# A change to a kernel

A Trainium2 kernel in raw Bass. Each change is traced through the code before it is run; then its result is given, and at the end why.

## The inputs

From the reference program:

~~~python
kernel_name = 'mk_prb_d1_jaxref_r8_f14b0e'
~~~

The reference program's inputs, by name, type and shape:

~~~text
L0_attn_x: float32 [1, 2048, 128]
L0_attn_proj_w: float32 [2, 128, 512]
L0_attn_proj_b: float32 [2, 512]
L0_attn_reto_w: float32 [2, 128, 128]
L0_attn_reto_b: float32 [2, 128]
L0_attn_ln1_g: float32 [2, 128]
L0_attn_ln1_b: float32 [2, 128]
L0_attn_ln2_g: float32 [2, 128]
L0_attn_ln2_b: float32 [2, 128]
L0_attn_ffn1_w: float32 [2, 128, 512]
L0_attn_ffn1_b: float32 [2, 512]
L0_attn_ffn2_w: float32 [2, 512, 128]
L0_attn_ffn2_b: float32 [2, 128]
L0_attn_lnf_g: float32 [128]
L0_attn_lnf_b: float32 [128]
L0_ffn_gate_w: float32 [8, 128]
L0_ffn_gate_b: float32 [8]
L0_ffn_w1: float32 [8, 256, 128]
L0_ffn_b1: float32 [8, 256]
L0_ffn_w2: float32 [8, 128, 256]
L0_ffn_b2: float32 [8, 128]
L0_ffn_w3: float32 [8, 256, 128]
L0_ffn_b3: float32 [8, 256]
L0_ffn_sw1: float32 [512, 128]
L0_ffn_sb1: float32 [512]
L0_ffn_sw2: float32 [128, 512]
L0_ffn_sb2: float32 [128]
L0_ffn_sw3: float32 [512, 128]
L0_ffn_sb3: float32 [512]
~~~

## The kernel

This version passes the check below. Parts that the changes do not touch are left out, as marked.

~~~python
from contextlib import ExitStack
import numpy as np
import concourse.bass as bass
from concourse import mybir
F32 = mybir.dt.float32
F32R = mybir.dt.float32r
ALU = mybir.AluOpType
ACT = mybir.ActivationFunctionType
AX_X = mybir.AxisListType.X
P = 128
N_TOK = 2048
NT = 4
MT = NT * P
MACROS = N_TOK // MT
LAYERS = 2
HEADS = 16
HD = P // HEADS
GROUPS = 4
GH = HEADS // GROUPS
GP = P // GROUPS
FFN = 4
# ... lines 22 to 25 left out
PER_LAYER = [("ln1_g", 1), ("ln1_b", 1), ("ln2_g", 1), ("ln2_b", 1), ("bq", 1), ("bk", 1), ("bx", 1),
             ("ffn1_b", FFN), ("bv", P), ("reto_b", P), ("ffn2_b", P)]
SMALL = ([("ident", P), ("causal", P), ("decay_q", P), ("decay_k", P), ("same_head", P), ("decay_chunk", 1),
          ("head_mask", GH), ("before", EXPERTS * EXPERTS), ("gate_b", EXPERTS), ("gate_w", EXPERTS),
          ("b1", UNITS * KB), ("b3", UNITS * KB), ("lnf_g", P), ("lnf_b", P), ("sb2", P)]
         + [(f"{n}_{l}", w) for l in range(LAYERS) for n, w in PER_LAYER])
LAYER_W = [("proj", 4 * P), ("reto", P), ("ffn1", FFN * P), ("ffn2", FFN * P)]
def columns(fields):
    at, where = 0, {}
    for name, width in fields:
        where[name] = (at, at + width)
# ... lines 37 to 63 stand in the diff
        self.before, self.total = [], []
        for steps in PHASES:
            at, n = {}, 0
            for step in steps:
                at[step] = n
                n += self.of(step)
            self.before.append(at)
# ... lines 71 to 79 stand in the diff
    def wait_all_before(self, eng, t, step):
# ... lines 81 to 92 stand in the diff
        self.ready.wait(eng, t, step, j + 1)
# ... lines 94 to 100 stand in the diff
        numbers = [(self.number(t, step, j), step, j, 0) for step, j in uses]
        if free is not None:
            numbers.append((self.number(t, *free) - 2, *free, 1))
        for number, step, j, earlier in sorted(numbers, key=lambda x: x[0]):
            last[number % 2] = (step, j, earlier)
        for step, j, earlier in last.values():
            bank, n = self.taken(t, step, j)
            n = n - earlier
            if t is not None or n > 0:
                eng.wait_ge(self.done[bank], n)
def retention_moe(nc, x, small, layer_w, w1, w3, w2, b2, select_c, out):
# ... lines 112 to 115 left out
    with ExitStack() as ctx:
# ... lines 117 to 120 left out
        def sem(name):
            return ctx.enter_context(nc.semaphore(name))
        small_s = sb("small_s", [P, n_small])
        layer_s = sb("layer_s", [P, LAYERS, n_layer])
# ... lines 125 to 130 left out
        pool_carrier = sb("pool_carrier", [P, 3 * len(STEPS)])
        dve_carrier = sb("dve_carrier", [P, len(STEPS)])
        x_in = sb("x_in", [P, NT, P])
        xn_next = sb("xn_next", [P, NT, P])
# ... lines 135 to 137 left out
        acc_next = sb("acc_next", [P, NT, P])
# ... lines 139 to 150 left out
        exps_sum = sb("exps_sum", [P, NT])
        chosen_sum = sb("chosen_sum", [P, NT])
        scale = sb("scale", [P, NT])
        res = sb("res", [P, NT, P])
# ... lines 155 to 157 left out
        acc = sb("acc", [P, NT, P])
        stats = sb("stats", [P, NT, 6])
        mean_var = sb("mean_var", [P, NT, 2])
        var_eps = sb("var_eps", [P, NT])
        rstd = sb("rstd", [P, NT])
        normed = sb("normed", [P, NT, P])
        hT = sb("hT", [P, MT])
        qT = sb("qT", [P, NT, P])
        q_hi, q_lo, k_hi, k_lo = [sb(n, [P, MT], F32R) for n in ("q_hi", "q_lo", "k_hi", "k_lo")]
        select = sb("select", [P, 4, GROUPS, P], F32R)
        k_stack = sb("k_stack", [P, GROUPS, MT], F32R)
        q_stack = sb("q_stack", [P, GROUPS, NT, GH, P], F32R)
        kT = sb("kT", [P, NT, P])
        k_tok = sb("k_tok", [P, NT, P])
        v_tok = sb("v_tok", [P, NT, P])
        v_heads = sb("v_heads", [P, NT, GROUPS, GH * GP])
        gateT = sb("gateT", [P, MT])
        retT = sb("retT", [P, MT])
        scores = sb("scores", [P, 2, GH, P])
        chunk_kv = sb("chunk_kv", [P, NT, P])
        state = sb("state", [P, LAYERS, NT, P])
# ... lines 179 to 181 left out
        out_s = sb("out_s", [P, NT, P])
        shared_p = psum("shared_p", [P, 2, MT])
        scores_p = psum("scores_p", [P, 2, MT])
        ret_p = psum("ret_p", [P, MT])
        up_p = psum("up_p", [P, 2, MT])
        down_p = psum("down_p", [P, MT])
        def col(name, l=None):
            a, b = where[name if l is None else f"{name}_{l}"]
            return small_s[:, a:b]
        def over(ap, n=NT):
            return ap.unsqueeze(1).broadcast_to([P, n, ap.shape[-1]])
        up_landed = [(gelus[:].rearrange("p a n -> p (a n)"), (0, slice(0, EXPERTS))),
                     (hidden[:].rearrange("p a k n -> p (a k n)"), (1, slice(0, EXPERTS))),
                     (scores[:].rearrange("p a j n -> p (a j n)")[:, 0:2 * P * KB], (0, slice(EXPERTS, UNITS))),
                     (scores[:].rearrange("p a j n -> p (a j n)")[:, 2 * P * KB:], (1, slice(EXPERTS, UNITS)))]
        select_landed = [b[:].rearrange("p i n -> p (i n)") for b in (kT, qT, k_tok, v_tok)]
        def up_part(parts, where):
            n, units = where
            return parts[:, n, units].rearrange("p u c -> p (u c)")
        def weight(name, l):
            a, b = where_w[name]
            return layer_s[:, l, a:b]
        def tiles(ap):
            return ap.rearrange("p (i n) -> p i n", i=NT)
        def tile_of(ap, i):
            return ap[:, i * P:(i + 1) * P]
        s_small, s_layer, s_w2, s_b2 = [sem(f"{n}_loaded") for n in ("small", "layer_w", "w2", "b2")]
        s_up = [sem(f"up_piece_{n}_loaded") for n in range(4)]
        s_x = sem("x_loaded")
        s_select_loaded = sem("select_loaded")
        s_select = sem("select_ready")
        s_up_hi = sem("up_hi_ready")
        s_up_lo = sem("up_lo_ready")
        s_filled = sem("constants_filled")
        s_out_bias = sem("out_bias_ready")
        s_stored = sem("out_stored")
        x_biased_ready = Count(sem("x_biased_ready"), {"next_norm": 1})
        var_next_ready = Count(sem("var_next_ready"), {"next_norm": 1})
        rstd_next_ready = Count(sem("rstd_next_ready"), {"next_norm": 1})
        xn_next_ready = Count(sem("xn_next_ready"), {"next_norm": 1})
# ... lines 222 to 243 stand in the diff
        hidden_ready = Count(sem("hidden_ready"), {"moe": 1}, credit=2)
# ... lines 245 to 251 stand in the diff
            for step in NEXT:
                step_of(None, step)
            weights_parts()
            with eng.Fori(0, MACROS - 1) as t:
                for step in STEPS:
                    step_of(t, step)
            for step in LAST_STEPS:
                step_of(MACROS - 1, step)
        block = ctx.enter_context(nc.Block())
        @block.sync
        def _(sp):
            sp.dma_start(x_in[:], x_v[0, :, :, :]).then_inc(s_x, 16)
            sp.dma_start(layer_s[:], layer_w).then_inc(s_layer, 16)
            for piece, (to, (n, units)) in enumerate(up_landed):
                sp.dma_start(to, (w1, w3)[n][:, units, :].rearrange("p u c -> p (u c)")).then_inc(s_up[piece], 16)
            sp.dma_start(w2_s[:], w2).then_inc(s_w2, 16)
            def step_of(t, step):
                if step[0] == "load" and t is not None:
                    xn_next_ready.wait_all_before(sp, t, step)
                    x_biased_ready.wait_all_before(sp, t, step)
                    sp.dma_start(x_in[:], x_v[t + 1, :, :, :]).then_inc(s_x, 16)
                if step[0] == "finish":
                    out_ready.wait(sp, t, step, 1)
                    sp.dma_start(out_v[t, :, :, :], out_s[:]).then_inc(s_stored, 16)
            run(sp, step_of)
            sp.wait_ge(s_stored, 16 * (MACROS + 1))
        @block.gpsimd
        def _(pool):
            pool.memset(minus_half[:], -0.5).then_inc(s_filled, 1)
            pool.memset(state[:], 0.0).then_inc(state_ready.sem, 1)
            pool.memset(v_heads[:], 0.0).then_inc(s_filled, 1)
            pool.wait_ge(s_small, 16)
            pool.tensor_tensor(out_bias[:], col("lnf_b"), col("sb2"), ALU.add).then_inc(s_out_bias, 1)
            pool.wait_ge(s_filled, 2)
            pool.wait_ge(s_out_bias, 1)
            def carry_wait(step, n=0):
                c = 3 * STEPS.index(step) + n
                pool.tensor_tensor(pool_carrier[:, c:c + 1], minus_half[:, 0:1], minus_half[:, 0:1], ALU.mult)
            def inverse_std(var_eps, done, to):
                pool.tensor_tensor(to[:], var_eps[:], minus_half[:], ALU.pow).then_inc(done.sem, 1)
# ... lines 292 to 306 stand in the diff
                elif kind == "norm":
                    l, w = step[1:]
                    var_ready.wait(pool, t, step, 1)
# ... lines 310 to 317 stand in the diff
                    l = step[1]
                    hi_ready.wait(pool, t, step, 1)
                    pool.tensor_tensor(k_lo[:], kT[:].rearrange("p i n -> p (i n)"), k_hi[:].bitcast(F32),
                                       ALU.subtract).then_inc(k_lo_ready.sem, 1)
                    shared.wait_taken(pool, t, (step, 3))
                    carry_wait(step)
                    for i in range(NT):
                        own = v_heads[:, i].rearrange("p g (b e) -> p g b e", e=HD)[:, :, 0:GH * GH:GH + 1, :]
                        ins = pool.tensor_copy(own, v_tok[:, i].rearrange("p (g j e) -> p g j e", g=GROUPS, e=HD))
                    ins.then_inc(v_heads_ready.sem, 1)
            run(pool, step_of)
        @block.scalar
        def _(act):
            act.dma_start(small_s[:], small).then_inc(s_small, 16)
            for part, landed in enumerate(select_landed):
# ... lines 333 to 335 left out
            act.activation(silus[:, 0, 0:1], col("ident")[:, 0:1], ACT.Silu).then_inc(silu_ready.sem, 1)
            def take(t, step, j, to, func=ACT.Copy, **more):
                shared.wait_product(act, t, step, j)
                bank = shared.bank(t, step, j)
                return act.activation(to, shared_p[0:to.shape[0], bank, :], func, **more).then_inc(shared.done[bank], 1)
            def step_of(t, step):
                kind = step[0]
                if kind == "begin":
                    down_ready.wait_all_before(act, t, step)
                    act.activation(xnT_hi[:], xnT_next[:], ACT.Copy).then_inc(xnT_ready.sem, 1)
                elif kind == "next_turn":
                    if t is not None:
                        xnT_ready.wait_all_before(act, t, step)
                    take(t, step, 0, xnT_next[:])
                elif kind == "next_gate":
                    shifted_ready.wait(act, t, step, 1)
                    act.activation(exps[:], shifted[:], ACT.Exp).then_inc(exps_ready.sem, 1)
                elif kind == "next_bias":
                    take(t, step, 0, cwT_next[:])
                elif kind == "turn":
                    l, w = step[1:]
                    take(t, step, 0, hT[:], ACT.Identity, scale=col(f"ln{w}_g", l), bias=col(f"ln{w}_b", l))
                elif kind == "project":
                    for n, (whole, hi) in enumerate(((kT, k_hi), (qT, q_hi))):
                        shared.wait_taken(act, t, (step, n))
                        act.activation(hi[:], whole[:].rearrange("p i n -> p (i n)"), ACT.Copy).then_inc(hi_ready.sem, 1)
                    take(t, step, 2, gateT[:], ACT.Silu, bias=col("bx", step[1]))
# ... lines 363 to 374 stand in the diff
                    for f in range(FFN):
                        take(t, step, f, gelus[:, f, :], ACT.Gelu, bias=col("ffn1_b", step[1])[:, f:f + 1])
                elif kind == "moe":
                    u, k = step[1:]
                    w1_ready.wait(act, t, step, 1)
                    hidden_ready.wait(act, t, step, -1)
                    act.activation(silus[:, k, :], up_p[:, 0, :], ACT.Silu,
                                   bias=col("b1")[:, u * KB + k:u * KB + k + 1]).then_inc(silu_ready.sem, 1)
            def weights_parts():
                act.wait_ge(s_select_loaded, 4 * 16)
                for part, landed in enumerate(select_landed):
                    ins = act.activation(select[:, part].rearrange("p g n -> p (g n)"), landed, ACT.Copy)
                ins.then_inc(s_select, 1)
                for n, (landed, where) in enumerate(up_landed):
                    act.wait_ge(s_up[n], 16)
                    act.activation(up_part(up_hi, where), landed, ACT.Copy).then_inc(s_up_hi, 1)
            run(act, step_of, weights_parts)
        @block.vector
        def _(dve):
# ... lines 394 to 399 stand in the diff
                if linked[0] != (phase_of(t), step):
                    linked[:] = [(phase_of(t), step), 0]
                linked[1] += 1
                ins.then_inc(dve_link.sem, 1)
                dve_link.wait(dve, t, step, linked[1])
            def normalise(t, step, rows, stats, mean_var, var_eps, rstd, to, var_done, rstd_done, done):
                for i in range(NT):
                    ins = dve.bn_stats(stats[:, i, :], rows[:, i, :])
                link(t, step, ins)
                c = STEPS.index(step)
                dve.memset(dve_carrier[:, c:c + 1], 0.0)
                for i in range(NT):
                    ins = dve.bn_aggr(mean_var[:, i, :], stats[:, i, :])
                link(t, step, ins)
                dve.tensor_scalar(var_eps[:], mean_var[:, :, 1], EPS, None, ALU.add).then_inc(var_done.sem, 1)
                rstd_done.wait(dve, t, step, 1)
                for i in range(NT):
                    ins = dve.tensor_scalar(to[:, i, :], rows[:, i, :], mean_var[:, i, 0:1], rstd[:, i:i + 1],
                                            ALU.subtract, ALU.mult)
                ins.then_inc(done.sem, 1)
            def product(t, step, j=0):
                shared.wait_product(dve, t, step, j)
                return shared_p[:, shared.bank(t, step, j), :]
            def taken(t, step, j, ins):
                ins.then_inc(shared.done[shared.bank(t, step, j)], 1)
            def gate(t, step):
                p = product(t, step)[:, 0:NT * EXPERTS].rearrange("p (i e) -> p i e", e=EXPERTS)
                if t is not None:
                    begun.wait_all_before(dve, t, step)
                taken(t, step, 0, dve.tensor_tensor(logits[:], p, over(col("gate_b")), ALU.add))
                shared.wait_taken(dve, t, (step, 0))
# ... lines 431 to 438 left out
                link(t, step, dve.tensor_tensor(ties[:].rearrange(flat), ties[:].rearrange(flat), over(col("before")), ALU.mult))
                link(t, step, dve.tensor_tensor(above[:], above[:], ties[:], ALU.add))
                link(t, step, dve.tensor_reduce(rank[:], above[:], AX_X, ALU.add))
                exps_ready.wait(dve, t, step, 1)
                dve.tensor_reduce(exps_sum[:], exps[:], AX_X, ALU.add)
                link(t, step, dve.scalar_tensor_tensor(out=chosen[:], in0=rank[:], scalar=1.5, in1=exps[:],
                                                       op0=ALU.is_lt, op1=ALU.mult))
                link(t, step, dve.tensor_reduce(chosen_sum[:], chosen[:], AX_X, ALU.add))
                link(t, step, dve.scalar_tensor_tensor(out=chosen_sum[:], in0=exps_sum[:], scalar=1e-20, in1=chosen_sum[:],
                                                       op0=ALU.mult, op1=ALU.add))
                link(t, step, dve.reciprocal(scale[:], chosen_sum[:]))
                dve.tensor_tensor(cw_next[:], chosen[:], scale[:].unsqueeze(2).broadcast_to([P, NT, EXPERTS]),
# ... lines 451 to 463 stand in the diff
            def step_of(t, step):
                kind = step[0]
                if kind == "begin":
                    xnT_ready.wait(dve, t, step, 1)
                    dve.tensor_tensor(xnT_lo[:], xnT_next[:], xnT_hi[:].bitcast(F32), ALU.subtract).then_inc(xn_lo_ready.sem, 1)
                elif kind == "next_norm":
                    dve.wait_ge(s_x, 16 if t is None else t * 16 + 32)
                    if t is not None:
                        begun.wait(dve, t, ("begin",), 1)
                    normalise(t, step, x_in, stats_next, mean_var_next, var_eps_next, rstd_next, xn_next,
                              var_next_ready, rstd_next_ready, xn_next_ready)
                elif kind == "next_gate":
                    gate(t, step)
# ... lines 477 to 491 stand in the diff
                        taken(t, step, j, dve.scalar_tensor_tensor(out=to[:], in0=tiles(product(t, step, j)), scalar=col(bias, l),
                                                                   in1=over(col(decay)), op0=ALU.add, op1=ALU.mult))
                    hi_ready.wait(dve, t, step, 2)
# ... lines 495 to 505 stand in the diff
                                                               in1=over(col("same_head")), op0=ALU.mult, op1=ALU.mult))
                    shared.wait_taken(dve, t, (step, 0))
# ... lines 508 to 529 stand in the diff
                    silu_ready.wait(dve, t, step, 1)
                    w3_ready.wait(dve, t, step, 1)
                    b = u * KB + k
                    dve.scalar_tensor_tensor(out=hidden[:, u % 2, k, :], in0=up_p[:, 1, :], scalar=col("b3")[:, b:b + 1],
                                             in1=silus[:, k, :], op0=ALU.add, op1=ALU.mult).then_inc(hidden_ready.sem, 1)
                    if k == 0 and u > 0:
                        add_to_acc(t, step, u - 1)
                elif kind == "moe_end":
                    add_to_acc(t, step, UNITS - 1)
# ... lines 539 to 546 stand in the diff
            def weights_parts():
                dve.wait_ge(s_select, 1)
                for n, (landed, where) in enumerate(up_landed):
                    dve.wait_ge(s_up_hi, n + 1)
                    dve.tensor_tensor(up_part(up_lo, where), landed, up_part(up_hi, where).bitcast(F32), ALU.subtract).then_inc(s_up_lo, 1)
            run(dve, step_of, weights_parts)
        @block.tensor
        def _(pe):
            pe.wait_ge(s_small, 16)
            shared_ready = shared.ready.sem
            def use(t, step, j=0, of=()):
                shared.wait_taken(pe, t, *of, free=(step, j))
                return shared_p[:, shared.bank(t, step, j), :]
            def turn(to, rows):
                for i in range(NT):
                    ins = pe.transpose(tile_of(to, i)[0:rows.shape[2], :], rows[:, i, :], col("ident"))
                ins.then_inc(shared_ready, 1)
            def tokens_product(to, lhs, rhs):
                n = rhs[0].shape[-1]
                for i in range(NT):
                    for b, (left, right) in enumerate(zip(lhs, rhs)):
# ... lines 568 to 594 stand in the diff
                    xn_next_ready.wait(pe, t, ("next_norm",), 1)
                    turn(use(t, step), xn_next)
                elif kind == "next_gate":
                    to = use(t, step, of=[(("next_turn",), 0)])
                    tokens_product(to, [xnT_next], [col("gate_w")]).then_inc(shared_ready, 1)
                elif kind == "next_bias":
                    cw_next_ready.wait(pe, t, ("next_gate",), 1)
                    turn(use(t, step), cw_next)
                elif kind == "next_acc":
                    to = use(t, step, of=[(("next_bias",), 0)])
                    pe.wait_ge(s_b2, 16)
                    tokens_product(to, [cwT_next], [b2_s[:]]).then_inc(shared_ready, 1)
                    if t is None:
                        pe.transpose(down_p[:, 0:P], col("ident"), col("ident")).then_inc(down_ready.sem, 1)
                elif kind == "turn":
                    normed_ready.wait(pe, t, ("norm", *step[1:]), 1)
                    turn(use(t, step), normed)
                elif kind == "project":
                    l = step[1]
                    pe.wait_ge(s_layer, 16)
                    for j, block_of in enumerate((1, 0, 3)):
                        to = use(t, step, j, of=[(("turn", l, 1), 0)])
                        pe.matmul(to, tile_of(weight("proj", l), block_of), hT[:], start=True, stop=True).then_inc(shared_ready, 1)
                    tokens_product(use(t, step, 3), [hT], [tile_of(weight("proj", l), 2)]).then_inc(shared_ready, 1)
                elif kind == "stack":
                    l, g = step[1:]
# ... lines 621 to 647 stand in the diff
                    for f in range(FFN):
                        to = use(t, step, f, of=[(("turn", l, 2), 0)])
                        pe.matmul(to, tile_of(weight("ffn1", l), f), hT[:], start=True, stop=True).then_inc(shared_ready, 1)
                elif kind == "ffn2":
                    l = step[1]
                    to = use(t, step, of=[(("ffn1", l), f) for f in range(FFN)])
                    tokens_product(to, [gelus[:, f, :] for f in range(FFN)],
                                   [tile_of(weight("ffn2", l), f) for f in range(FFN)]).then_inc(shared_ready, 1)
                elif kind == "moe":
                    u, k = step[1:]
                    if (u, k) == (0, 0):
                        xn_lo_ready.wait(pe, t, ("begin",), 1)
# ... lines 660 to 666 left out
                elif kind == "moe_end":
                    down(t, step, UNITS - 1)
            def up(n, u, k):
                parts = ((up_hi, xnT_hi), (up_hi, xnT_lo), (up_lo, xnT_hi))
                for b, (w, xt) in enumerate(parts):
                    ins = pe.matmul(up_p[:, n, :], tile_of(w[:, n, u], k), xt[:], start=(b == 0), stop=(b == len(parts) - 1))
                return ins
            def down(t, step, u):
                if u == 0:
                    pe.wait_ge(s_w2, 16)
                hidden_ready.wait(pe, t, ("moe", u, KB - 1), 1)
                acc_updated.wait(pe, t, step, 0)
# ... lines 679 to 687 left out
def selections():
    s = np.zeros((P, 4, GROUPS, 4, GP), np.float32)
    for part, copies in enumerate(((0, 2), (1, 3), (0, 1), (2, 3))):
        for g in range(GROUPS):
            for c in copies:
                s[np.arange(GP) + g * GP, part, g, c, np.arange(GP)] = 1
    return s.reshape(P, 4, -1)
def laid_out(a):
# ... lines 696 to 701 left out
    f = {
# ... lines 703 to 706 left out
        "head_mask": ((r[:, None] // HD) % GH == np.arange(GH)[None, :]).astype(np.float32),
        "before": rows((e[None, :] < e[:, None]).astype(np.float32)),
# ... lines 709 to 711 left out
        "lnf_g": rows(a["L0_attn_lnf_g"]), "lnf_b": rows(a["L0_attn_lnf_b"]), "sb2": rows(a["L0_ffn_sb2"]),
    }
    for l in range(LAYERS):
# ... lines 715 to 721 left out
    by_in = lambda w: w.reshape(LAYERS, -1, P, w.shape[-1]).transpose(2, 0, 1, 3).reshape(P, LAYERS, -1)
# ... lines 723 to 742 left out
~~~

## The check

Each version is built for the chip and then run in the instruction-level simulator with its race detector on. The run must end, and the outputs must be finite and agree with the reference within bounds. A version can fail by a data race, a semaphore race, a deadlock, NaN or inf, wrong values, a read of memory that it has not written, or a refusal by the build. The simulator fills memory that was never written with NaN and refuses most reads of bytes that still belong to an earlier tile. The race detector takes semaphore waits and drains, with what follows from them, as order. Queue order serves between TensorE's matmuls and transposes, except in the row-tile case below; on another engine it does not order a compute instruction's write after an earlier compute instruction's read, whatever the distance. It also counts as data races, when nothing orders them, two engines on one PSUM bank and 32-partition quadrant, reads included; two matmuls from different row tiles of one tiling mode into one bank and quadrant; and two Pool instructions in which different Q7 cores both read or both write the same 16 partitions, the cores being counted from each operand's start partition. A wait on an engine's compute instruction covers its earlier compute instructions. Most reads of SBUF or PSUM bytes last written under another tensor's name are refused, padding included.

## Change 1, to the kernel above

~~~diff
--- before.py
+++ after.py
@@ -37,27 +37,32 @@
         at += width
     return where, at
 MOE = "moe"
-def layer_steps(l, extra):
-    return [("turn", l, 1), MOE, ("project", l), *extra[0], MOE, ("stack", l, 0), ("stack", l, 1), ("turn_k", l),
-            ("score", l, 0), MOE, ("stack", l, 2), ("retain", l, 0), ("state", l), ("score", l, 1), MOE,
-            ("stack", l, 3), ("retain", l, 1), ("score", l, 2), MOE, ("retain", l, 2), ("score", l, 3), *extra[1],
-            ("retain", l, 3), ("reto", l), ("norm", l, 2), MOE, MOE, ("turn", l, 2), *extra[2], MOE,
-            ("ffn1", l), *extra[3], ("ffn2", l)]
+def retention_steps(l):
+    return [("stack", l, 0), MOE, ("stack", l, 1), ("score", l, 0, 0), ("turn_k", l), ("score", l, 0, 1), ("pv", l, 0, 0),
+            MOE, ("stack", l, 2), ("score", l, 1, 0), ("pv", l, 0, 1), ("state", l), ("score", l, 1, 1), ("pv", l, 1, 0), MOE,
+            ("stack", l, 3), ("score", l, 2, 0), ("pv", l, 1, 1), MOE, ("score", l, 2, 1), ("pv", l, 2, 0),
+            MOE, ("score", l, 3, 0), ("pv", l, 2, 1), ("score", l, 3, 1), ("pv", l, 3, 0), ("pv", l, 3, 1), ("inter", l),
+            MOE, ("reto", l)]
 def numbered(steps):
     halves = iter([("moe", u, k) for u in range(UNITS) for k in range(KB)])
     steps = [next(halves) if step is MOE else step for step in steps]
     return steps + list(halves)
 STEPS = numbered(
-    [("begin",), ("load",), ("norm", 0, 1), MOE]
-    + layer_steps(0, ([], [], [], [("next_norm",)]))
-    + [("norm", 1, 1), MOE, ("next_turn",)]
-    + layer_steps(1, ([("next_gate",)], [("next_bias",)], [("next_acc",)], []))
-    + [("norm", 1, 3), MOE]) + [("moe_end",), ("finish",)]
-NEXT = [("load",), ("next_norm",), ("next_turn",), ("next_gate",), ("next_bias",), ("next_acc",)]
+    [("begin",), ("load",)] + retention_steps(0)
+    + [("norm", 0, 2), MOE, MOE, ("turn", 0, 2), MOE, ("ffn1", 0), ("next_norm",), ("ffn2", 0),
+       ("norm", 1, 1), MOE, ("next_turn",), ("next_gate",), ("turn", 1, 1), MOE, ("project", 1), MOE]
+    + retention_steps(1)
+    + [("norm", 1, 2), ("next_bias",), MOE, MOE, ("turn", 1, 2), ("norm", 0, 1), ("ffn1", 1), ("turn", 0, 1), ("ffn2", 1),
+       ("norm", 1, 3), ("next_acc",), ("project", 0)]) + [("moe_end",), ("finish",)]
+NEXT = [("load",), ("next_norm",), ("next_turn",), ("next_gate",), ("next_bias",), ("norm", 0, 1), ("turn", 0, 1),
+        ("next_acc",), ("project", 0)]
+assert [step for step in STEPS if step in NEXT] == NEXT
 LAST_STEPS = [step for step in STEPS if step not in NEXT]
 PHASES = (NEXT, STEPS, LAST_STEPS)
 def phase_of(t):
     return 0 if t is None else 2 if isinstance(t, int) else 1
+def projected(l):
+    return ("project", l) if l > 0 else ("made", "project", l)
 class Count:
     def __init__(self, sem, adds, credit=0):
         self.sem, self.adds, self.credit = sem, adds, credit
@@ -71,9 +76,16 @@
             self.total.append(n)
     def of(self, step):
         return self.adds.get(step, self.adds.get(step[0], 0))
+    def steps_before(self, t, step):
+        if step[0] != "made":
+            return self.before[phase_of(t)][step]
+        step = step[1:]
+        left = self.total[1] - self.before[1][step]
+        assert phase_of(t) > 0 and left == self.total[0] - self.before[0][step]
+        return -left
     def value(self, t, step, n):
         phase = phase_of(t)
-        n += self.before[phase][step] + self.credit
+        n += self.steps_before(t, step) + self.credit
         return n if phase == 0 else t * self.total[1] + (self.total[0] + n)
     def wait(self, eng, t, step, n):
         eng.wait_ge(self.sem, self.value(t, step, n))
@@ -81,12 +93,15 @@
         self.wait(eng, t, step, 0)
 USES_OF = {"turn": 1, "project": 4, "stack": 2, "turn_k": 1, "state": 1, "reto": 1, "ffn1": FFN, "ffn2": 1,
            "next_turn": 1, "next_gate": 1, "next_bias": 1, "next_acc": 1}
+def last_pair(g, h):
+    return divmod(2 * g + h - 1, 2)
 class SharedBanks:
     def __init__(self, ready, done):
         self.ready, self.done = Count(ready, USES_OF), done
-        assert all(n % 2 == 0 for n in self.ready.total[:2])
+        self.skipped = self.ready.total[0] % 2
+        assert self.ready.total[1] % 2 == 0
     def number(self, t, step, j):
-        return self.ready.before[phase_of(t)][step] + j
+        return self.ready.steps_before(t, step) + j + (self.skipped if t is None else 0)
     def bank(self, t, step, j=0):
         return self.number(t, step, j) % 2
     def wait_product(self, eng, t, step, j=0):
@@ -94,7 +109,7 @@
     def taken(self, t, step, j=0):
         n = self.number(t, step, j) // 2 + 1
         if t is not None:
-            n = t * (self.ready.total[1] // 2) + (self.ready.total[0] // 2 + n)
+            n = t * (self.ready.total[1] // 2) + ((self.ready.total[0] + self.skipped) // 2 + n)
         return self.bank(t, step, j), n
     def wait_taken(self, eng, t, *uses, free=None):
         last = {}
@@ -222,22 +237,23 @@
         shifted_ready = Count(sem("shifted_ready"), {"next_gate": 1})
         exps_ready = Count(sem("exps_ready"), {"next_gate": 1})
         cw_next_ready = Count(sem("cw_next_ready"), {"next_gate": 1})
-        begun = Count(sem("begin_copies"), {"begin": 3})
+        begun = Count(sem("begin_copies"), {"begin": 2})
         xnT_ready = Count(sem("xnT_ready"), {"begin": 1})
         var_ready = Count(sem("var_ready"), {"norm": 1})
         rstd_ready = Count(sem("rstd_ready"), {"norm": 1})
         normed_ready = Count(sem("normed_ready"), {"norm": 1})
-        res_biased = Count(sem("res_biased"), {"norm": 1})
+        res_biased = Count(sem("res_biased"), {"norm": 1, ("norm", 0, 1): 0})
         hi_ready = Count(sem("k_and_q_hi_ready"), {"project": 2})
         k_lo_ready = Count(sem("k_lo_ready"), {"project": 1})
         q_lo_ready = Count(sem("q_lo_ready"), {"project": 1})
         xn_lo_ready = Count(sem("xn_lo_ready"), {"begin": 1})
         v_heads_ready = Count(sem("v_heads_ready"), {"project": 1})
-        state_ready = Count(sem("state_ready"), {"state": NT - 1} | {("retain", l, GROUPS - 1): 1 for l in range(LAYERS)}, credit=1)
-        scored = Count(sem("scores_in_psum"), {"score": 2, "retain": NT - 2})
-        masked = Count(sem("scores_masked"), {"score": 2, "retain": NT - 2})
-        retained = Count(sem("retention_in_psum"), {("retain", l, GROUPS - 1): 1 for l in range(LAYERS)})
-        gated = Count(sem("retention_gated"), {("retain", l, GROUPS - 1): 1 for l in range(LAYERS)})
+        state_ready = Count(sem("state_ready"), {"state": NT - 1, "inter": 1}, credit=1)
+        scored = Count(sem("scores_in_psum"), {"score": 2})
+        masked = Count(sem("scores_masked"), {"score": 2})
+        scores_used = Count(sem("scores_used"), {"pv": 2})
+        retained = Count(sem("retention_in_psum"), {"inter": 1})
+        gated = Count(sem("retention_gated"), {"inter": 1})
         w1_ready = Count(sem("w1_product"), {"moe": 1})
         w3_ready = Count(sem("w3_product"), {"moe": 1})
         silu_ready = Count(sem("silu_ready"), {"moe": 1}, credit=1)
@@ -245,7 +261,7 @@
         down_steps = {("moe", u, 0): 1 for u in range(1, UNITS)} | {("moe_end",): 1}
         down_ready = Count(sem("down_product"), down_steps, credit=1)
         acc_updated = Count(sem("acc_updated"), down_steps, credit=1)
-        out_ready = Count(sem("out_ready"), {"finish": 1}, credit=1)
+        out_ready = Count(sem("out_ready"), {"finish": 1})
         dve_link = Count(sem("vector_link"), {"norm": 2, "next_norm": 2, "next_gate": 9})
         shared = SharedBanks(sem("shared_product"), [sem("shared_taken_0"), sem("shared_taken_1")])
         def run(eng, step_of, weights_parts=lambda: None):
@@ -292,15 +308,15 @@
             def step_of(t, step):
                 kind = step[0]
                 if kind == "begin":
-                    out_ready.wait_all_before(pool, t, step)
+                    normed_ready.wait_all_before(pool, t, step)
+                    pool.tensor_tensor(res[:], xn_next[:], over(col("reto_b", 0)), ALU.add).then_inc(begun.sem, 1)
+                    acc_updated.wait_all_before(pool, t, step)
                     carry_wait(step)
-                    pool.tensor_copy(res[:], xn_next[:]).then_inc(begun.sem, 1)
-                    acc_updated.wait_all_before(pool, t, step)
-                    carry_wait(step, 1)
                     pool.tensor_copy(cw[:], cw_next[:]).then_inc(begun.sem, 1)
-                    pool.tensor_copy(acc[:], acc_next[:]).then_inc(begun.sem, 1)
                 elif kind == "next_norm":
                     pool.wait_ge(s_x, 16 if t is None else t * 16 + 32)
+                    if t is not None:
+                        acc_updated.wait(pool, t, ("moe", 1, 0), 1)
                     pool.tensor_tensor(acc_next[:], x_in[:], over(out_bias[:]), ALU.add).then_inc(x_biased_ready.sem, 1)
                     var_next_ready.wait(pool, t, step, 1)
                     inverse_std(var_eps_next, rstd_next_ready, rstd_next)
@@ -310,8 +326,8 @@
                     inverse_std(var_eps, rstd_ready, rstd)
                     normed_ready.wait(pool, t, step, 1)
                     if w == 3:
-                        pool.tensor_tensor(normed[:], normed[:], over(col("lnf_g")), ALU.mult).then_inc(res_biased.sem, 1)
-                    else:
+                        pool.tensor_tensor(out_s[:], out_s[:], over(col("lnf_g")), ALU.mult).then_inc(res_biased.sem, 1)
+                    elif (l, w) != (0, 1):
                         bias = col("reto_b" if w == 1 else "ffn2_b", l)
                         pool.tensor_tensor(res[:], res[:], over(bias), ALU.add).then_inc(res_biased.sem, 1)
                 elif kind == "project":
@@ -363,12 +379,11 @@
                 elif kind == "stack":
                     g = step[2]
                     take(t, step, 0, k_stack[:, g, :])
-                    if g < GROUPS - 1:
-                        shared.wait_product(act, t, step, 1)
-                        for j in range(GH):
-                            ins = act.activation(q_stack[:, g, :, j, :], tiles(shared_p[:, shared.bank(t, step, 1), :]), ACT.Copy,
-                                                 scale=col("head_mask")[:, j:j + 1])
-                        ins.then_inc(shared.done[shared.bank(t, step, 1)], 1)
+                    shared.wait_product(act, t, step, 1)
+                    for j in range(GH):
+                        ins = act.activation(q_stack[:, g, :, j, :], tiles(shared_p[:, shared.bank(t, step, 1), :]), ACT.Copy,
+                                             scale=col("head_mask")[:, j:j + 1])
+                    ins.then_inc(shared.done[shared.bank(t, step, 1)], 1)
                 elif kind == "turn_k":
                     take(t, step, 0, k_tok[:].rearrange("p i n -> p (i n)"))
                 elif kind == "ffn1":
@@ -394,6 +409,7 @@
             dve.memset(stats[:], 0.0).then_inc(hidden_ready.sem, 2)
             dve.memset(mean_var[:], 0.0).then_inc(acc_updated.sem, 1)
             dve.memset(rank[:], 0.0).then_inc(s_stored, 16)
+            dve.memset(exps_sum[:], 0.0).then_inc(shared.done[0], shared.skipped)
             dve.wait_ge(s_small, 16)
             linked = [None, 0]
             def link(t, step, ins):
@@ -451,13 +467,16 @@
                                   ALU.mult).then_inc(cw_next_ready.sem, 1)
             def add_to_acc(t, step, u):
                 down_ready.wait(dve, t, step, 1)
+                acc_updated.wait(dve, t, step, 0)
+                sums = acc
                 if u == 0:
-                    begun.wait(dve, t, ("begin",), 3)
-                acc_updated.wait(dve, t, step, 0)
+                    begun.wait(dve, t, ("begin",), 2)
+                    shared.wait_taken(dve, t, (("made", "next_acc"), 0))
+                    sums = acc_next
                 if u < EXPERTS:
                     for i in range(NT):
                         ins = dve.scalar_tensor_tensor(out=acc[:, i, :], in0=tile_of(down_p, i), scalar=cw[:, i, u:u + 1],
-                                                       in1=acc[:, i, :], op0=ALU.mult, op1=ALU.add)
+                                                       in1=sums[:, i, :], op0=ALU.mult, op1=ALU.add)
                 else:
                     ins = dve.tensor_tensor(acc[:], tiles(down_p[:]), acc[:], ALU.add)
                 ins.then_inc(acc_updated.sem, 1)
@@ -477,15 +496,18 @@
                 elif kind == "next_acc":
                     x_biased_ready.wait(dve, t, ("next_norm",), 1)
                     taken(t, step, 0, dve.tensor_tensor(acc_next[:], tiles(product(t, step)), acc_next[:], ALU.add))
-                    if t is None:
-                        dve.memset(out_s[:], 0.0).then_inc(out_ready.sem, 1)
                 elif kind == "norm":
                     l, w = step[1:]
                     if (l, w) == (0, 1):
-                        begun.wait(dve, t, ("begin",), 1)
+                        xn_next_ready.wait(dve, t, ("next_norm",), 1)
+                        if t is not None:
+                            shared.wait_product(dve, t, ("turn", LAYERS - 1, 2))
                     else:
                         shared.wait_taken(dve, t, (("reto", l) if w == 2 else ("ffn2", l - 1 if w == 1 else l), 0))
-                    normalise(t, step, res, stats, mean_var, var_eps, rstd, normed, var_ready, rstd_ready, normed_ready)
+                    if w == 3:
+                        dve.wait_ge(s_stored, t * 16 + 16)
+                    normalise(t, step, xn_next if (l, w) == (0, 1) else res, stats, mean_var, var_eps, rstd,
+                              out_s if w == 3 else normed, var_ready, rstd_ready, normed_ready)
                 elif kind == "project":
                     l = step[1]
                     for j, (to, bias, decay) in enumerate(((kT, "bk", "decay_k"), (qT, "bq", "decay_q"))):
@@ -495,11 +517,6 @@
                     dve.tensor_tensor(q_lo[:], qT[:].rearrange("p i n -> p (i n)"), q_hi[:].bitcast(F32),
                                       ALU.subtract).then_inc(q_lo_ready.sem, 1)
                     taken(t, step, 3, dve.tensor_tensor(v_tok[:], tiles(product(t, step, 3)), over(col("bv", l)), ALU.add))
-                elif kind == "stack" and step[2] == GROUPS - 1:
-                    p = tiles(product(t, step, 1))
-                    for j in range(GH):
-                        ins = dve.tensor_scalar(q_stack[:, GROUPS - 1, :, j, :], p, col("head_mask")[:, j:j + 1], None, ALU.mult)
-                    taken(t, step, 1, ins)
                 elif kind == "state":
                     l = step[1]
                     taken(t, step, 0, dve.scalar_tensor_tensor(out=chunk_kv[:], in0=tiles(product(t, step)), scalar=col("decay_chunk"),
@@ -508,22 +525,26 @@
                     for i in range(NT - 1):
                         state_ready.wait(dve, t, step, i)
                         next_state(l, i)
-                elif kind in ("score", "retain"):
-                    l, g = step[1:]
+                elif kind == "score":
                     for n in range(2):
+                        if step[2:] != (0, 0):
+                            scores_used.wait(dve, t, ("pv", step[1], *last_pair(*step[2:])), n + 1)
                         scored.wait(dve, t, step, n + 1)
                         dve.tensor_tensor(scores[:, n], scores_p[:, n, :].rearrange("p (j n) -> p j n", j=GH),
                                           over(col("causal"), GH), ALU.mult).then_inc(masked.sem, 1)
-                    if kind == "retain" and g == GROUPS - 1:
-                        retained.wait(dve, t, step, 1)
-                        shared.wait_taken(dve, t, (("project", l), 2))
-                        dve.tensor_tensor(retT[:], ret_p[:], gateT[:], ALU.mult).then_inc(gated.sem, 1)
-                        state_ready.wait(dve, t, step, 0)
-                        next_state(l, NT - 1)
+                elif kind == "inter":
+                    l = step[1]
+                    retained.wait(dve, t, step, 1)
+                    shared.wait_taken(dve, t, (projected(l), 2))
+                    dve.tensor_tensor(retT[:], ret_p[:], gateT[:], ALU.mult).then_inc(gated.sem, 1)
+                    state_ready.wait(dve, t, step, 0)
+                    next_state(l, NT - 1)
                 elif kind in ("reto", "ffn2"):
                     l = step[1]
-                    norm = ("norm", l, 1 if kind == "reto" else 2)
-                    res_biased.wait(dve, t, norm, 1)
+                    if (kind, l) == ("reto", 0):
+                        begun.wait(dve, t, ("begin",), 1)
+                    else:
+                        res_biased.wait(dve, t, ("norm", l, 1 if kind == "reto" else 2), 1)
                     taken(t, step, 0, dve.tensor_tensor(res[:], tiles(product(t, step)), res[:], ALU.add))
                 elif kind == "moe":
                     u, k = step[1:]
@@ -539,8 +560,7 @@
                 elif kind == "finish":
                     res_biased.wait(dve, t, ("norm", LAYERS - 1, 3), 1)
                     acc_updated.wait(dve, t, ("moe_end",), 1)
-                    dve.wait_ge(s_stored, t * 16 + 16)
-                    dve.tensor_tensor(out_s[:], normed[:], acc[:], ALU.add).then_inc(out_ready.sem, 1)
+                    dve.tensor_tensor(out_s[:], out_s[:], acc[:], ALU.add).then_inc(out_ready.sem, 1)
             def next_state(l, i):
                 dve.scalar_tensor_tensor(out=state[:, l, (i + 1) % NT], in0=state[:, l, i], scalar=col("decay_chunk"),
                                          in1=chunk_kv[:, i], op0=ALU.mult, op1=ALU.add).then_inc(state_ready.sem, 1)
@@ -568,27 +588,6 @@
                         ins = pe.matmul(to[:, i * n:(i + 1) * n], tile_of(left, i), right,
                                         start=(b == 0), stop=(b == len(rhs) - 1))
                 return ins
-            def score(g, i):
-                pe.matmul(scores_p[:, i % 2, :], tile_of(k_stack[:, g], i), q_stack[:, g, i].rearrange("p j n -> p (j n)"),
-                          start=True, stop=True).then_inc(scored.sem, 1)
-            def retain(t, step):
-                l, g = step[1:]
-                if g == 0:
-                    v_heads_ready.wait(pe, t, ("project", l), 1)
-                for i in range(NT):
-                    of = ("score", l, g) if i < 2 else step
-                    masked.wait(pe, t, of, i % 2 + 1)
-                    for j in range(GH):
-                        ins = pe.matmul(ret_p[g * GP:(g + 1) * GP, i * P:(i + 1) * P], v_heads[:, i, g, j * GP:(j + 1) * GP],
-                                        scores[:, i % 2, j, :], start=(i == 0 and j == 0), stop=False, skip_group_check=True)
-                    if i + 2 < NT:
-                        score(g, i + 2)
-                if g == GROUPS - 1:
-                    for i in range(NT):
-                        if i < 2:
-                            state_ready.wait(pe, t, ("state", l), i * (NT - 1))
-                        ins = pe.matmul(tile_of(ret_p, i), state[:, l, i], qT[:, i], start=False, stop=True, skip_group_check=True)
-                    ins.then_inc(retained.sem, 1)
             def step_of(t, step):
                 kind = step[0]
                 if kind == "next_turn":
@@ -621,27 +620,48 @@
                     pe.wait_ge(s_select, 1)
                     for j, (hi, lo) in enumerate(((k_hi, k_lo), (q_hi, q_lo))):
                         if g == 0:
-                            (k_lo_ready, q_lo_ready)[j].wait(pe, t, ("project", l), 1)
+                            (k_lo_ready, q_lo_ready)[j].wait(pe, t, projected(l), 1)
                         to = use(t, step, j)
                         pe.matmul(to, select[:, 2 * j, g], hi[:], start=True, stop=False)
                         pe.matmul(to, select[:, 2 * j + 1, g], lo[:], start=False, stop=True).then_inc(shared_ready, 1)
                 elif kind == "turn_k":
-                    turn(use(t, step, of=[(("project", step[1]), 0)]), kT)
+                    turn(use(t, step, of=[(projected(step[1]), 0)]), kT)
                 elif kind == "state":
                     l = step[1]
-                    to = use(t, step, of=[(("turn_k", l), 0), (("project", l), 3)])
+                    to = use(t, step, of=[(("turn_k", l), 0), (projected(l), 3)])
                     for i in range(NT):
                         ins = pe.matmul(tile_of(to, i), k_tok[:, i], v_tok[:, i], start=True, stop=True)
                     ins.then_inc(shared_ready, 1)
                 elif kind == "score":
-                    l, g = step[1:]
-                    shared.wait_taken(pe, t, (("stack", l, g), 0), (("stack", l, g), 1))
-                    score(g, 0)
-                    score(g, 1)
-                elif kind == "retain":
-                    retain(t, step)
+                    l, g, h = step[1:]
+                    if h == 0:
+                        shared.wait_taken(pe, t, (("stack", l, g), 0), (("stack", l, g), 1))
+                    for n in range(2):
+                        if (g, h) != (0, 0):
+                            masked.wait(pe, t, ("score", l, *last_pair(g, h)), n + 1)
+                        i = 2 * h + n
+                        pe.matmul(scores_p[:, n, :], tile_of(k_stack[:, g], i), q_stack[:, g, i].rearrange("p j n -> p (j n)"),
+                                  start=True, stop=True).then_inc(scored.sem, 1)
+                elif kind == "pv":
+                    l, g, h = step[1:]
+                    if (g, h) == (0, 0):
+                        v_heads_ready.wait(pe, t, projected(l), 1)
+                    for n in range(2):
+                        i = 2 * h + n
+                        masked.wait(pe, t, ("score", *step[1:]), n + 1)
+                        for j in range(GH):
+                            ins = pe.matmul(ret_p[g * GP:(g + 1) * GP, i * P:(i + 1) * P], v_heads[:, i, g, j * GP:(j + 1) * GP],
+                                            scores[:, n, j, :], start=(i == 0 and j == 0), stop=True, skip_group_check=True)
+                        ins.then_inc(scores_used.sem, 1)
+                elif kind == "inter":
+                    l = step[1]
+                    for i in range(NT):
+                        if i < 2:
+                            state_ready.wait(pe, t, ("state", l), i * (NT - 1))
+                        ins = pe.matmul(tile_of(ret_p, i), state[:, l, i], qT[:, i], start=False, stop=True, skip_group_check=True)
+                    ins.then_inc(retained.sem, 1)
                 elif kind == "reto":
-                    gated.wait(pe, t, ("retain", step[1], GROUPS - 1), 1)
+                    gated.wait(pe, t, ("inter", step[1]), 1)
                     tokens_product(use(t, step), [retT], [weight("reto", step[1])]).then_inc(shared_ready, 1)
                 elif kind == "ffn1":
                     l = step[1]
~~~

### Trace

1. Hunks in order.
- Step lists: `retention_steps` replaces `layer_steps`. `("norm",0,1)`, `("turn",0,1)` and `("project",0)` join `NEXT`. `projected` is added.
- `Count`: `steps_before` accepts `"made"` steps.
- `SharedBanks`: an odd prologue total through `skipped`; `number` and `taken` shift.
- Counts: `begun` 2, `res_biased`, `state_ready`, `scored`, `masked`, new `scores_used`, `retained`, `gated`; `out_ready` loses its credit.
- Pool: begin writes `res` from `xn_next`; `acc_next` gains a wait; norm 3 scales `out_s`.
- Scalar: all four groups of `q_stack`.
- Vector: a memset of `exps_sum` increments `done[0]`; u == 0 adds from `acc_next`; norms read `xn_next` or write `out_s`; score and inter replace retain.
- Tensor: score, pv and inter on `scores_p` and `ret_p`; waits go through `projected`.

2. Do the bank numbers hold? `NEXT` uses next_turn 1, next_gate 1, next_bias 1, turn 1, next_acc 1, project 4, which is 9, so `skipped` = 1. `STEPS` uses, per layer, turn 2, project 4, stack 8, turn_k 1, state 1, reto 1, ffn1 4, ffn2 1 = 22. Twice that plus 4 is 48, even. Prologue numbers run 1 to 9. `done[0]` receives the memset and uses 2, 4, 6, 8, total 5; `done[1]` receives 1, 3, 5, 7, 9, total 5. At t = 0 number 0 gives bank 0 and n = 5 + 1 = 6, the next increment. At t = 1 it gives 24 + 6 = 30. This is consistent.

3. Can the first waits be met? next_turn as `free` has number -1 and n = 1 - 1 = 0, so no wait is issued. next_gate has number 2, bank 0, n = 2 - 1 = 1, met by the memset alone, since its own take follows the product. No deadlock or ambiguity arises there.

4. project 0 is the last step that uses the shared banks in both lists: left is 4 in `STEPS` (48 - 44) and 4 in `NEXT` (9 - 5). Its j = 2 becomes -2, bank 0, n = 0, hence `done[0]` >= 5 at t = 0, which is prologue use 8. next_acc: left 5 in both; -5 gives bank 1, n = -2, hence 3, which is uses 1, 3, 5. In the last macro the same formula gives t * 24 + 3. The assertions hold.

5. Is `scores` reused safely? score (0,1) waits `("pv", l, 0, 0)` n + 1, and score (3,1) waits pv (3,0). For (0,0) the Vector write follows `scored`, issued by TensorE after all earlier pv matmuls; a wait covers the earlier ones. `scores_p[:, n]` is rewritten only after `masked` of the previous pair. Each n has its own bank. This closes.

6. Does the begin step on Pool have its data? `normed_ready.wait_all_before` includes norm (0,1), whose Vector work follows `cw_next` in both lists, so both `xn_next` and `cw_next` are complete. The next writer of `xn_next` waits `begun` 1. The `res` readers of norm 3 have finished by that wait. This also closes.

7. Which buffers does the prologue now write? The enlarged `NEXT` runs `("project", 0)` with t None. The Vector branch does `scalar_tensor_tensor(out=to[:], ...)` for `kT` and `qT`, then `tensor_tensor(v_tok[:], ...)`. Before the change no project ran in `NEXT`; project 0 came after `weights_parts`. What else lives in those tensors at that time? The unchanged line reads `select_landed = [b[:].rearrange("p i n -> p (i n)") for b in (kT, qT, k_tok, v_tok)]`.

8. When is the landed data consumed? Still in `run`: `for step in NEXT: step_of(None, step)`, then `weights_parts()`. Scalar's `weights_parts` does `act.wait_ge(s_select_loaded, 4 * 16)` and then copies `select[:, part]` from `landed` for parts 0 to 3. So the copy of part 0 from `kT` is issued after Scalar's prologue project. That project itself waits for Vector's take of j = 0 before reading `kT` into `k_hi`. Thus the selection matrix in `kT` has been replaced by keys before it is read.

9. Could a wait hold Vector back until the copies are done? Vector's printed start has `dve.wait_ge(s_small, 16)`. Its prologue then waits on `s_x`, Pool's rstd, `x_biased_ready`, `xn_next_ready`, `exps_ready`, its own `dve_link`, shared products, its own take in the gate and `hi_ready`. TensorE's project waits `s_layer`, the `turn` take and bank release. None of these is `s_select_loaded`, and `s_select` is incremented only after the copies; Vector waits for it only in its own `weights_parts`, after project 0. The landing loads start from Scalar (the body, lines 333 to 335, is left out), with completion counted on `s_select_loaded`. The Trainium skill's DMA page says data is in place only when the full increment has arrived. `small_s` being loaded says nothing about the select pieces.

10. Could an unseen line save it? A hidden wait before the prologue would order the DMA writes against Vector's, but not Scalar's later read of `v_tok`. Vector writes `v_tok` at project j = 3, and Scalar's last prologue waits are `hi_ready` sources j = 0, 1 and product j = 2. `shared_ready` for j = 2 precedes j = 3. So Scalar's read of `v_tok` for part 3 and Vector's write of `v_tok` have no edge in either direction. The race survives any ordering of the loads.

11. Are the other landing buffers disturbed? `gelus`, `hidden` and `scores` first get kernel data in ffn1, moe and score, none of which is in `NEXT`. The first score follows moe (0,0), whose up-part waits lie in left-out lines; the printed code gives no fault there.

12. Does something stop the kernel earlier? `out_ready` without credit matches sync's wait of 1 per finish. Norm 3 waits `s_stored` t * 16 + 16, met by the initial memset at t = 0. `acc_next` as source at u = 0 is guarded by the made next_acc, and its rewrite waits for `acc_updated` of `("moe", 1, 0)`. The new Scalar `q_stack` group 3 reads PSUM and writes SBUF, legal as for groups 0 to 2. No cycle or illegal operand appears.

13. Ranking. The `v_tok` conflict between Vector and Scalar in the prologue is unordered on every schedule, and the printed lines show no edge from the select loads to Vector's writes of `kT`, `qT` and `v_tok`. Wrong values from a clobbered `select` would follow, but the race detector should report the unordered accesses first. The forecast is a data race on the buffers where the selection matrices land.

Verdict before the run: it fails with a data race (chance of passing: 4 in 100).

### Result

The version failed with a data race.

~~~text
RaceCondition: Single-core race (core 0)
WRITE(kT) without proper synchronization with prior op WRITE(kT) that updates select_loaded to 16, but this WRITE only waited on select_loaded >= 0. The prior op is SDMA packets on HWDGE queue of Activation (qActDynamicHW) engines 0,1,2,3,4,5,6,7,8,9,10,11,12,13,14,15 (#1 on engine 0).
Prior Instruction I-230 : ACT DMACopy out=[dt.float32@kT_set:[[512, 128], [1, 512]]] in=[dt.float32@in_select_set:[[2048, 128], [1, 512]]] queue=qActDynamicHW mode=Copy oob_is_err=True cce_op=AluOpType.bypass single_packet=False ant_dge_precooked=True  update:S[select_loaded]+=16
Current Instruction I-785 : DVE TensorScalarPtr wait:S[shared_product]>=6 out=[dt.float32@kT_set:[[512, 128], [1, 512]]] in=[dt.float32@shared_p_set:[[1024, 128], [1, 512]], dt.float32@small_s_set+1154:[[1939, 128], [1, 1]], dt.float32@small_s_set+384:[[1939, 128], [0, 4], [1, 128]]] op0=AluOpType.add reverse0=False op1=AluOpType.mult reverse1=False apply_transpose=False is_tensor_scalar_addr=False is_scalar_tensor_tensor=True is_tensor_tensor_scan=False negate_second_output=False  update:S[shared_taken_0]++1
~~~

## Trying a fix

Steps 7 to 9 found this fault. I-230 is Scalar's load of selection part 0 into `kT`, which raises `select_loaded` to 16. I-785 is Vector's key write in prologue `project`, which waits only on `shared_product` >= 6. `qT` and `v_tok` share the slip, so all three need other landing buffers, unused until `s_select`.

~~~diff
--- before.py
+++ after.py
@@ -210,5 +210,5 @@
                      (scores[:].rearrange("p a j n -> p (a j n)")[:, 0:2 * P * KB], (0, slice(EXPERTS, UNITS))),
                      (scores[:].rearrange("p a j n -> p (a j n)")[:, 2 * P * KB:], (1, slice(EXPERTS, UNITS)))]
-        select_landed = [b[:].rearrange("p i n -> p (i n)") for b in (kT, qT, k_tok, v_tok)]
+        select_landed = [b[:].rearrange("p i n -> p (i n)") for b in (chunk_kv, acc, k_tok, out_s)]
         def up_part(parts, where):
             n, units = where
~~~

`chunk_kv`, `acc` and `out_s` have the same shape and no printed prologue use; the change removed the `out_s` memset. Vector writes each first after its `s_select` wait, which follows Scalar's copies and the loads. `k_tok` is rewritten only after TensorE's stack has waited for `s_select`. No space or count changes. The risk left is a second fault in the reordered steps or in left-out lines, hidden so far by this early race. Chance of passing: 72 in 100.

The patched version passed the check.

The run confirms that moving three of the four landings cures the fault; the patched version was not run on a chip. Vector's own `dve.wait_ge(s_select, 1)` now stands before its first writes to `chunk_kv`, `acc` and `out_s`. The patch adds no wait and gives up no overlap and no part of the change; the three buffers merely hold the selection pieces until the copies are made. The printed code shows no further place to mend.

## Why change 1 failed

The deciding rule comes from the message: two writes to one buffer, the first by a DMA, need something between them that proves that DMA complete, such as a wait on its completion, made directly or through another engine that has made it. Before the change, `dve.wait_ge(s_select, 1)` in Vector's `weights_parts` preceded the first `project` and supplied it.

A chip would be harmed too: an early load is overwritten before Scalar copies it, and a late one may overwrite keys. The Trainium skill's DMA page says that data has landed only at the full semaphore increment.

The trace in hindsight. Steps 7 to 9 decided it, and they hold, except that the last sentence of step 8 is true only for a load that lands before Vector's write of `kT`; a later load overwrites the keys instead. Step 9 lacked the Scalar lines that start the loads and some Vector lines; the message settles both for `kT`. Step 13 put the `v_tok` conflict of Vector and Scalar first, while the message names the DMA write and the Vector write of `kT`, which steps 9 and 13 also covered. The `v_tok` pair was not reported in any run; the patched version no longer lands anything in `v_tok`. The recounts of 9 prologue uses, 48 per macro and 5 increments on each bank agree with the code; the message's `shared_product` >= 6 bears out only the five uses before the prologue's `project`.

To carry over. When a step moves ahead of a one-time setup block, list every tensor that it writes and check whether any serves as a landing buffer for loads which that block waits for and copies out.
